# A change to a kernel

A Trainium2 kernel in raw Bass. Each change is traced through the code before it is run; then its result is given, and at the end why.

## The inputs

From the reference program:

~~~python
kernel_name = 'mk_xattn_seq_d4_seqx_r8_bc9e06'
~~~

The reference program's inputs, by name, type and shape:

~~~text
x: float32 [32, 64, 256]
ctx_2048: float32 [32, 64, 256]
mask_1x1xSxS2_fc1: float32 [1, 1, 64, 64]
mask_Bx1xSxS2_ff1: float32 [32, 1, 64, 64]
L0_xattn_w_qk: float32 [64, 64]
L0_xattn_w_v: float32 [64, 64]
L0_xattn_b_v: float32 [64]
L0_xattn_w_t: float32 [64, 64]
L0_xattn_b_t: float32 [64]
L1_xattn_ln1_s: float32 [256]
L1_xattn_ln1_b: float32 [256]
L1_xattn_w_qkv: float32 [256, 768]
L1_xattn_b_qkv: float32 [768]
L1_xattn_w_ao: float32 [256, 256]
L1_xattn_b_ao: float32 [256]
L1_xattn_ln2_s: float32 [256]
L1_xattn_ln2_b: float32 [256]
L1_xattn_w_q: float32 [256, 256]
L1_xattn_b_q: float32 [256]
L1_xattn_w_kv: float32 [256, 512]
L1_xattn_b_kv: float32 [512]
L1_xattn_w_co: float32 [256, 256]
L1_xattn_b_co: float32 [256]
L1_xattn_ln3_s: float32 [256]
L1_xattn_ln3_b: float32 [256]
L1_xattn_w1: float32 [256, 1024]
L1_xattn_b1: float32 [1024]
L1_xattn_w2: float32 [1024, 256]
L1_xattn_b2: float32 [256]
L2_xattn_ln1_s: float32 [256]
L2_xattn_ln1_b: float32 [256]
L2_xattn_w_qkv: float32 [256, 768]
L2_xattn_b_qkv: float32 [768]
L2_xattn_w_ao: float32 [256, 256]
L2_xattn_b_ao: float32 [256]
L2_xattn_ln2_s: float32 [256]
L2_xattn_ln2_b: float32 [256]
L2_xattn_w_q: float32 [256, 256]
L2_xattn_b_q: float32 [256]
L2_xattn_w_kv: float32 [256, 512]
L2_xattn_b_kv: float32 [512]
L2_xattn_w_co: float32 [256, 256]
L2_xattn_b_co: float32 [256]
L2_xattn_ln3_s: float32 [256]
L2_xattn_ln3_b: float32 [256]
L2_xattn_w1: float32 [256, 1024]
L2_xattn_b1: float32 [1024]
L2_xattn_w2: float32 [1024, 256]
L2_xattn_b2: float32 [256]
L3_xattn_ln1_w: float32 [256]
L3_xattn_ln1_b: float32 [256]
L3_xattn_ln2_w: float32 [256]
L3_xattn_ln2_b: float32 [256]
L3_xattn_maa_x: float32 [256]
L3_xattn_maa_w1: float32 [256, 160]
L3_xattn_maa_w2: float32 [5, 32, 256]
L3_xattn_maa_stack: float32 [5, 256]
L3_xattn_time_decay: float32 [256]
L3_xattn_decay_w1: float32 [256, 64]
L3_xattn_decay_w2: float32 [64, 256]
L3_xattn_faaaa: float32 [32, 8]
L3_xattn_Wr: float32 [256, 256]
L3_xattn_Wk: float32 [256, 256]
L3_xattn_Wv: float32 [256, 256]
L3_xattn_Wg: float32 [256, 256]
L3_xattn_Wo: float32 [256, 256]
L3_xattn_gn_w: float32 [256]
L3_xattn_gn_b: float32 [256]
L3_xattn_ffn_maa_k: float32 [256]
L3_xattn_ffn_maa_r: float32 [256]
L3_xattn_ffn_Wk: float32 [256, 256]
L3_xattn_ffn_Wr: float32 [256, 256]
L3_xattn_ffn_Wv: float32 [256, 256]
~~~

## The kernel

This version passes the check below. Parts that the changes do not touch are left out, as marked.

~~~python
from contextlib import ExitStack
import numpy as np
import concourse.bass as bass
from concourse import mybir
F32 = mybir.dt.float32
ALU = mybir.AluOpType
ACT = mybir.ActivationFunctionType
AX = mybir.AxisListType.X
P = 128
B, S, D = 32, 64, 256
T = B * S
NP = 4
GT = NP * P
GB = GT // S
NG = T // GT
NC = D // P
NH, HD = 16, 16
NPAIR = NH // 2
PF = 2 * HD
NR = P // PF
NPP = NPAIR // 2
VW = PF + 1
DFF = 1024
NJ = DFF // P
LAYERS = 2
TURNS = LAYERS * NG
# ... lines 27 to 30 left out
SETS = {"first": 3, "middle": 3, "last": 4}
# ... lines 32 to 40 left out
WL, WL_SETS, WL_COLS = packed(first=(("qk", 2 * D), ("v", D)), middle=(("ao", D), ("k2", D), ("v2", D), ("q2", D)),
                              last=(("co", D), ("w1", DFF)))
VL, VL_SETS, VL_COLS = packed(first=(("ln1_s", 2), ("ln1_b", 2), ("bq", 4), ("bk", 2)),
                              middle=(("ln2_s", 2), ("ln2_b", 2), ("bq2", 4), ("bk2", 2)),
                              last=(("ln3_s", 2), ("ln3_b", 2), ("b1", NJ)))
RL, RL_SETS, RL_COLS = packed(first=(("bv", D),), middle=(("bao", D), ("bv2", D), ("bco", D)), last=(("b2", D),))
# ... lines 47 to 56 left out
def build(nc, io):
    ctx = ExitStack()
    with ctx:
        def sb(name, *shape):
            return ctx.enter_context(nc.sbuf_tensor(name, [P, *shape], F32))
        ps = ctx.enter_context(nc.psum_tensor("ps", [P, 8, 512], F32))
        x_mid = nc.dram_tensor("x_mid", [T, D], F32, kind="Internal").ap()
        sem = lambda n: ctx.enter_context(nc.semaphore(n))
        ld_b, ld_c = sem("ld_b"), sem("ld_c")
        ld_set = {s: sem("ld_" + s) for s in SETS}
        sizes_b = {"self_q": (NC, GB, 2, S), "self_k": (NC, GB, NR, S), "self_v": (GB, NPP, 2 * VW)}
# ... lines 68 to 70 left out
        area = sb("area", max(sum(map(size, sizes_b.values())), sum(map(size, sizes_c.values()))))
# ... lines 72 to 78 left out
        with ExitStack() as layer_ctx:
            def sb(name, *shape):
                return layer_ctx.enter_context(nc.sbuf_tensor(name, [P, *shape], F32))
            weights |= {
                "wl": sb("wl", NC, WL_COLS), "w2": sb("w2", NJ, D), "vl": sb("vl", VL_COLS), "rl": sb("rl", RL_COLS),
# ... lines 84 to 88 left out
def load_set(w, io, layer, s):
    wl, vl, rl = (slice(*spans[s]) for spans in (WL_SETS, VL_SETS, RL_SETS))
# ... lines 91 to 104 left out
def phase_a(nc, io, ps, w, x_mid, ld_b, ld_set):
    ctx = ExitStack()
    with ctx:
# ... lines 108 to 130 left out
        def _(sp):
# ... lines 132 to 140 left out
            with sp.Fori(0, NG - 1) as it:
# ... lines 142 to 149 left out
            sp.wait_ge(out_ok, NP * NG)
            sp.dma_start(o_rows[NG - 1], x_out[:, :, :]).then_inc(stored, 16)
            sp.wait_ge(stored, 16 * NG)
        @block.gpsimd
        def _(pool):
# ... lines 155 to 158 left out
            with pool.Fori(0, NG) as it:
                pool.wait_ge(out_free, it + 1)
                for p in range(NP):
                    pool.wait_ge(gate_ok, NP * it + p + 1)
                    pool.tensor_tensor(x_out[:, p, :], x_keep[:, p, :], gate[:, p % 2, :], ALU.add).then_inc(out_ok, 1)
        @block.tensor
        def _(pe):
            pe.wait_ge(ld_w, 16 * 3)
            with pe.Fori(0, NG) as it:
# ... lines 168 to 179 left out
                def energy(p):
# ... lines 181 to 183 left out
                    for j in range(2):
                        for b in range(2):
                            h = slice(b * S, (b + 1) * S)
# ... lines 187 to 222 left out
        def _(act):
            act.wait_ge(ld_w, 16 * 3)
            with act.Fori(0, NG) as it:
# ... lines 226 to 230 left out
                def exps(p):
# ... lines 232 to 234 left out
                    for i in range(4):
                        a = act.activation(att[:, p % 2, i, :], ps[:, EN + 2 * (p % 2) + i // 2, (i % 2) * D:(i % 2 + 1) * D],
                                           ACT.Exp, bias=neg_max[:, p, i:i + 1], accum_out=row_sum[:, p, i:i + 1])
                    a.then_inc(exp_ok, 1)
                def relu(p):
# ... lines 240 to 242 left out
                    act.activation(gate[:, p % 2, :], ps[:, TPS, 0:D], ACT.Relu, bias=bt[:, 0:1]).then_inc(gate_ok, 1)
# ... lines 244 to 257 left out
        def _(dve):
            dve.wait_ge(ld_w, 16 * 3)
            with dve.Fori(0, NG) as it:
# ... lines 261 to 265 left out
                def values(p):
                    dve.wait_ge(xv_ps, NP * it + p + 1)
                    dve.tensor_tensor(xv_b[:, p % 2, :].rearrange("q (j c) -> q j c", j=2),
                                      ps[:, XV, 0:D].rearrange("q (j c) -> q j c", j=2),
                                      bv[:, :].unsqueeze(1).broadcast_to([P, 2, P]), ALU.add).then_inc(xvb_ok, 1)
# ... lines 271 to 281 left out
                def difference(p):
                    dve.wait_ge(xr_ps, NP * it + p + 1)
                    dve.tensor_scalar(col_inv[:, p % 2, :], ps[:, XR, D:2 * D], 1e-7, None, ALU.add).then_inc(eps_ok, 1)
# ... lines 285 to 293 left out
                values(0)
                for p in range(NP):
                    row_max(p)
                    scale_values(p)
                    if p + 1 < NP:
                        values(p + 1)
# ... lines 300 to 302 left out
def phase_b(nc, io, ps, w, x_mid, ld_b, ld_c, ld_set):
    ctx = ExitStack()
    with ctx:
# ... lines 306 to 309 left out
        def sems(n, name):
            return [sem(f"{name}{i + 1}") for i in range(n)]
        x_in, x_cur, x_mlp, x_out = sb("x_in", NP, D), sb("x_cur", NP, D), sb("x_mlp", NP, D), sb("x_out", NP, D)
        enc = sb("enc", NC, GT)
# ... lines 314 to 317 left out
        hT = sb("hT", NC, GT)
        qM = [w["self_q"], sb("cross_q", NC, GB, 2, S)]
        kB = [w["self_k"], sb("cross_k", NC, GB, NR, S)]
        vP = [w["self_v"], sb("cross_v", GB, NPP, 2 * VW)]
        sc = sb("sc", 2, 2, NPAIR, S)
        neg_max = sb("neg_max", 2, 2 * NPAIR)
        pT = sb("pT", 2, NPP, P)
        inv_sum, c_tok = sb("inv_sum", 2, NPAIR), sb("c_tok", 2, P)
        cT = sb("cT", 2, GT)
        pre, poly = sb("pre", 4, GT), sb("poly", 4, GT)
        act_g = sb("act_g", NJ, GT)
# ... lines 329 to 335 stand in the diff
        pT_ps, pT_ok, v_sum_ps, inv_ok, tok_ok, c_ps, c_ok = (sem(n) for n in ("pT_ps", "pT_ok", "v_sum_ps", "inv_ok", "tok_ok", "c_ps", "c_ok"))
        o_ps, res_ok = sem("o_ps"), sem("res_ok")
        hid_ps, pre_ok, sq_ok, poly_ok, arg_ok, th_ok, g_ok = (sem(n) for n in ("hid_ps", "pre_ok", "sq_ok", "poly_ok", "arg_ok", "th_ok", "g_ok"))
        m_ps, out_ok = sem("m_ps"), sem("out_ok")
        rows = x_mid.rearrange("(g p q) d -> g q p d", p=NP, q=P)
        enc_cols = io["ctxT"].rearrange("(c p) (g t) -> g p c t", p=P, g=NG)
        mask_rows = io["cross_mask"].rearrange("(g b q) k -> g q b k", b=GB, q=S)
        def weight(n, c, a=0, b=None):
            lo, hi = WL[n]
            return w["wl"][:, c, lo + a:hi if b is None else lo + b]
        def vec(n, i, f=slice(0, P)):
            return w["vl"][f, VL[n][0] + i:VL[n][0] + i + 1]
        def row(n):
            return w["rl"][:, slice(*RL[n])]
        def tile(a, n, p):
            return (2 * n + a) * NP + p
        def after(engine, semaphore, count):
            if not (isinstance(count, int) and count == 0):
# ... lines 354 to 359 stand in the diff
            def one(view, group):
                return view[bass.ds(group, 1)].rearrange("g p c t -> (g p) c t")
            def load_enc(n, src):
                sp.wait_ge(v_ps[1], 2 * n)
                sp.dma_start(enc[:, :, :], src).then_inc(ld_enc, 16)
            def load_mask(n, src):
# ... lines 366 to 368 left out
            def load_x(n, src):
                sp.wait_ge(res_ok, tile(0, n, 0) - NP)
# ... lines 371 to 379 left out
            def mark_ready(s, layer):
                sp.wait_ge(ld_set[s], 16 * SETS[s] * (layer + 1))
                sp.sem_inc(ready[s], NG)
            sp.dma_start(x_in[:, :, :], rows[0]).then_inc(ld_x, 16)
            sp.dma_start(enc[:, :, :], enc_cols[0]).then_inc(ld_enc, 16)
# ... lines 385 to 389 left out
            load_x(1, rows[1])
            with sp.Fori(0, NG - 2) as it:
                load_enc(it + 1, one(enc_cols, it + 1))
                load_mask(it + 1, one(mask_rows, it + 1))
                load_x(it + 2, one(rows, it + 2))
                store(it, one(rows, it))
# ... lines 396 to 403 stand in the diff
            mark_ready("first", 1)
# ... lines 405 to 412 stand in the diff
            load_x(n + 2, rows[1])
            store(n, rows[n])
            reload("last")
            mark_ready("last", 1)
            with sp.Fori(NG, TURNS - 2) as it:
                load_enc(it + 1, one(enc_cols, it - (NG - 1)))
                load_mask(it + 1, one(mask_rows, it - (NG - 1)))
                load_x(it + 2, one(rows, it - (NG - 2)))
                store(it, one(rows, it - NG))
            n = TURNS - 2
            load_enc(n + 1, enc_cols[NG - 1])
            load_mask(n + 1, mask_rows[NG - 1])
            store(n, rows[NG - 2])
# ... lines 426 to 428 left out
            store(TURNS - 1, rows[NG - 1])
        @block.gpsimd
        def _(pool):
            pool.wait_ge(smask_ok, 2)
            pool.wait_ge(zero_ok, N_ZERO)
            def add_bias(ln, n, p):
                if ln < 2:
                    pool.wait_ge(xc_ok[ln], NP * n + p + 1 if ln == 0 else tile(0, n, p) + 1)
                    x = (x_in, x_cur)[ln]
                    pool.tensor_tensor(x[:, p, :], x[:, p, :], row(("bao", "bco")[ln]), ALU.add).then_inc(bias_ok[ln], 1)
                else:
                    pool.wait_ge(res_ok, tile(1, n, p) + 1)
                    pool.wait_ge(out_ok, NP * n + NP)
                    pool.tensor_tensor(x_mlp[:, p, :], x_cur[:, p, :], row("b2"), ALU.add).then_inc(bias_ok[ln], 1)
            def add_mask(a, n, p):
                pool.wait_ge(mul_ok, tile(a, n, p) + 1)
# ... lines 445 to 450 left out
                pool.tensor_tensor(t, t, m, ALU.add).then_inc(add_ok, 1)
# ... lines 452 to 457 left out
            def cube(n, j):
                pool.wait_ge(poly_ok, NJ * n + j + 1)
                pool.tensor_tensor(poly[:, j % 4, :], poly[:, j % 4, :], pre[:, j % 4, :], ALU.mult).then_inc(arg_ok, 1)
            def cross(n, nxt):
                add_mask(1, n, 0)
                add_mask(1, n, 1)
                pool.wait_ge(ready["last"], n + 1)
                if nxt is not None:
                    pool.wait_ge(ready["middle"], nxt + 1)
                for p in range(NP):
# ... lines 468 to 473 left out
                    if nxt is not None:
                        if p >= 2:
                            add_mask(0, nxt, p - 2)
                        add_bias(0, nxt, p)
                if nxt is None:
                    inv_std(1, n, NP - 1)
                    add_bias(2, n, NP - 1)
                    for j in range(NJ):
                        cube(n, j)
            def self_attention(n, last):
                if last is None:
                    add_mask(0, n, 0)
                    add_mask(0, n, 1)
                    pool.wait_ge(ready["middle"], n + 1)
                    for p in range(NP):
                        add_bias(0, n, p)
                cubes = ((), (0, 1), (2, 3, 4), (5, 6)) if last is not None else ((),) * NP
                for p in range(NP):
                    if p >= 1:
                        inv_std(0, n, p - 1)
                    elif last is not None:
# ... lines 495 to 497 left out
                    if p == 0 and last is not None:
# ... lines 499 to 505 left out
                if last is not None:
                    cube(last, NJ - 1)
# ... lines 508 to 516 left out
        @block.tensor
        def _(pe):
            pe.wait_ge(ld_b, 16 * N_B_CONST)
            pe.wait_ge(zero_ok, N_ZERO)
            def project_T(name, rhs, c, done, first=0, bank=YB):
                for k in range(NC):
# ... lines 523 to 534 stand in the diff
            def norm_T(ln, n):
                for p in range(NP):
                    pe.wait_ge(xc_ok[min(ln, 1)], (NP * n if ln == 0 else tile(ln - 1, n, 0)) + p + 1)
                    for c in range(NC):
                        mm = pe.transpose(ps[:, NORM_BANK[ln] + c, p * P:(p + 1) * P], xc[:, p, c * P:(c + 1) * P], w["ident"][:, :])
                mm.then_inc(ln_ps[ln], 1)
# ... lines 541 to 546 stand in the diff
                if c == 0:
                    pe.wait_ge(h_ok[0], 2 * n + 2)
                    pe.wait_ge(ready["first"], n + 1)
                project_T("qk", hT, c, q_ps[0])
            def keys_1(n, c):
# ... lines 552 to 579 stand in the diff
                        mm = pe.matmul(ps[:, SC + b, c * D:(c + 1) * D], qM[a][:, c, 2 * p + b, :, :].rearrange("f h q -> f (h q)"),
                                       kB[a][:, c, 2 * p + b, :, :].rearrange("f r k -> f (r k)"), start=True, stop=True)
                mm.then_inc(sc_ps, 1)
            def probs_T(a, n, p):
                pe.wait_ge(exp_ok, tile(a, n, p) + 1)
                for b in range(2):
# ... lines 586 to 589 left out
            def times_v(a, n, p):
                if p == 0:
                    pe.wait_ge(v_ok[a], 2 * n + 2)
                pe.wait_ge(pT_ok, 2 * tile(a, n, p) + 2)
                after(pe, c_ok, tile(a, n, p))
                after(pe, res_ok, tile(a, n, p))
# ... lines 596 to 605 left out
            def out_project(a, n, p):
                if p == 0:
                    pe.wait_ge(ready[("middle", "last")[a]], n + 1)
                pe.wait_ge(c_ok, tile(a, n, p) + 1)
                for par in range(2):
                    mm = pe.matmul(ps[:, OUT, 0:D], cT[:, par, p * P:(p + 1) * P], weight(("ao", "co")[a], par),
                                   start=(par == 0), stop=(par == 1))
# ... lines 613 to 620 stand in the diff
            def hidden(n, j):
                if j < 2:
                    pe.wait_ge(h_ok[2], 2 * n + 2)
                else:
                    pe.wait_ge(sq_ok, NJ * n + j - 1)
                for k in range(NC):
# ... lines 627 to 640 stand in the diff
            def cross(n, nxt):
                beside = nxt is not None
                if beside:
                    first_norm_T(nxt)
                scores(1, n, 0)
                if beside:
                    queries_1(nxt, 0)
                scores(1, n, 1)
# ... lines 649 to 670 stand in the diff
                    third_norm_T(n, None)
                    hidden(n, 0)
                    hidden(n, 1)
# ... lines 674 to 680 stand in the diff
                    scores(0, n, 0)
                    scores(0, n, 1)
                for p in range(NP):
                    probs_T(0, n, p)
                    if p >= 1:
                        out_project(0, n, p - 1)
                    elif beside:
                        out_project(1, last, NP - 1)
                    if beside and p == 1:
                        third_norm_T(last, n)
# ... lines 691 to 713 stand in the diff
            for c in range(2):
                queries_1(0, c)
            for c in range(2):
# ... lines 717 to 722 stand in the diff
                self_attention(it + 1, it)
            cross(TURNS - 1, None)
        @block.scalar
        def _(act):
            act.wait_ge(ld_b, 16 * N_B_CONST)
            act.wait_ge(zero_ok, N_ZERO)
            def norm_out(ln, n):
                act.wait_ge(ready[("first", "middle", "last")[ln]], n + 1)
                act.wait_ge(ln_ps[ln], n + 1)
                for c in range(NC):
                    act.activation(hT[:, c, :], ps[:, (YB, CX, YB)[ln] + c, :], ACT.Identity, bias=vec(f"ln{ln + 1}_b", c),
                                   scale=vec(f"ln{ln + 1}_s", c)).then_inc(h_ok[ln], 1)
            def queries(a, n, c):
                act.wait_ge(q_ps[a], 2 * n + c + 1)
# ... lines 737 to 749 stand in the diff
                act.activation(t, t, ACT.Exp).then_inc(exp_ok, 1)
            def copy_pT(a, n, p):
                for b in range(2):
                    act.wait_ge(pT_ps, 2 * tile(a, n, p) + b + 1)
                    act.activation(pT[:, b, :, :].rearrange("k i q -> k (i q)"), ps[:, PT + b, :], ACT.Copy).then_inc(pT_ok, 1)
            def copy_cT(a, n, p):
# ... lines 756 to 758 left out
            def pre_square(n, j):
                act.wait_ge(hid_ps, NJ * n + j + 1)
                if j >= 4:
                    act.wait_ge(g_ok, NJ * n + j - 3)
                act.activation(pre[:, j % 4, :], ps[:, YB + j % 2, :], ACT.Identity, bias=vec("b1", j)).then_inc(pre_ok, 1)
                act.activation(poly[:, j % 4, :], ps[:, YB + j % 2, :], ACT.Square, bias=vec("b1", j)).then_inc(sq_ok, 1)
            def tanh(n, j):
                act.wait_ge(arg_ok, NJ * n + j + 1)
                t = poly[:, j % 4, :]
                act.activation(t, t, ACT.Tanh, scale=GELU_C).then_inc(th_ok, 1)
            def cross(n, nxt):
                beside = nxt is not None
                if beside:
                    norm_out(0, nxt)
                    queries(0, nxt, 0)
# ... lines 774 to 788 stand in the diff
                    pre_square(n, 0)
                    for j in range(NJ):
                        if j + 1 < NJ:
                            pre_square(n, j + 1)
                        tanh(n, j)
            def self_attention(n, last):
                beside = last is not None
                if not beside:
                    exps(0, n, 0)
                for p in range(NP):
                    if p >= 1:
                        copy_cT(0, n, p - 1)
                    elif beside:
                        copy_cT(1, last, NP - 1)
# ... lines 803 to 812 stand in the diff
                            tanh(last, 0)
                        elif p == 2:
                            pre_square(last, 2)
                            tanh(last, 1)
                            pre_square(last, 3)
                            tanh(last, 2)
                            pre_square(last, 4)
                        elif p == 3:
# ... lines 821 to 826 left out
                if beside:
                    pre_square(last, 7)
                    tanh(last, 6)
                    tanh(last, 7)
                norm_out(1, n)
# ... lines 832 to 840 stand in the diff
                self_attention(it + 1, it)
            cross(TURNS - 1, None)
        @block.vector
        def _(dve):
            for a in range(2):
                dve.memset(kB[a][:, :, :, :, :], 0.0).then_inc(zero_ok, 1)
                dve.memset(vP[a][:, :, :, :], 0.0).then_inc(zero_ok, 1)
            dve.wait_ge(zero_ok, 4)
            for a in range(2):
                for odd in range(2):
                    dve.memset(vP[a][odd * S:(odd + 1) * S, :, :, odd * VW + PF:odd * VW + VW], 1.0).then_inc(zero_ok, 1)
# ... lines 852 to 856 left out
            dve.tensor_scalar(self_add[:, :], w["self_mask"][:, :], 10000.0, -10000.0, ALU.mult, ALU.add).then_inc(smask_ok, 1)
            dve.wait_ge(smask_ok, 2)
            def stats(s, count, src, tiles):
                for p in tiles:
                    dve.bn_stats(bn[:, p, :], src[:, p, :]).then_inc(bn_ok[s], 1)
                dve.wait_ge(bn_ok[s], count + tiles[-1] + 1)
# ... lines 863 to 865 left out
                for p in tiles:
                    dve.wait_ge(mv_ok[s], count + p + 1)
                    dve.tensor_scalar(var[:, p:p + 1], mv[:, p, 1:2], EPS, None, ALU.add).then_inc(var_ok[s], 1)
            def norm(s, count, src, p):
                dve.wait_ge(rstd_ok[s], count + p + 1)
                dve.tensor_scalar(xc[:, p, :], src[:, p, :], mv[:, p, 0:1], rstd[:, p:p + 1], ALU.subtract, ALU.mult).then_inc(xc_ok[s], 1)
            def first_norm(n):
                dve.wait_ge(ld_x, 16 * n + 16)
                stats(0, NP * n, x_in, range(NP))
                if not isinstance(n, int):
# ... lines 876 to 895 stand in the diff
                dve.wait_ge(ld_mask, 32 * n + 32)
                dve.tensor_scalar(cross_mul[:, :, :], raw_mask[:, :, :], HD ** -0.5, None, ALU.mult).then_inc(cmask_ok, 1)
                dve.tensor_scalar(cross_add[:, :, :], raw_mask[:, :, :], 10000.0, -10000.0, ALU.mult, ALU.add).then_inc(cmask_ok, 1)
                dve.wait_ge(cmask_ok, 2 * n + 2)
            def mask(a, n, p):
                dve.wait_ge(sc_ps, tile(a, n, p) + 1)
                if a == 0:
                    dve.tensor_tensor(sc[:, p % 2, :, :, :].rearrange("q b i k -> q (b i) k"),
                                      ps[:, SC:SC + 2, :].rearrange("q b (i k) -> q (b i) k", k=S),
                                      self_mul[:, :].unsqueeze(1).broadcast_to([P, 2 * NPAIR, S]), ALU.mult).then_inc(mul_ok, 1)
                else:
                    dve.tensor_tensor(sc[:, p % 2, :, :, :], ps[:, SC:SC + 2, :].rearrange("q b (i k) -> q b i k", k=S),
                                      cross_mul[:, 2 * p:2 * p + 2, :].unsqueeze(2).broadcast_to([P, 2, NPAIR, S]),
                                      ALU.mult).then_inc(mul_ok, 1)
            def subtract_max(a, n, p):
                dve.wait_ge(add_ok, tile(a, n, p) + 1)
                t = sc[:, p % 2, :, :, :].rearrange("q b i k -> q (b i) k")
                dve.tensor_reduce(neg_max[:, p % 2, :], t, AX, ALU.max, negate=True).then_inc(max_ok, 1)
                dve.wait_ge(max_ok, tile(a, n, p) + 1)
                dve.tensor_tensor(t, t, neg_max[:, p % 2, :].unsqueeze(2).broadcast_to([P, 2 * NPAIR, S]), ALU.add).then_inc(sub_ok, 1)
            def normalize(a, n, p):
                dve.wait_ge(v_sum_ps, tile(a, n, p) + 1)
                pairs = ps[:, CX:CX + 2, 0:NPAIR * VW].rearrange("q b (i v) -> q b i v", v=VW)
                dve.reciprocal(inv_sum[:, :, :], pairs[:, :, :, PF:VW].rearrange("q b i v -> q b (i v)")).then_inc(inv_ok, 1)
                dve.wait_ge(inv_ok, tile(a, n, p) + 1)
                for par in range(2):
                    h = slice(par * S, (par + 1) * S)
# ... lines 923 to 926 left out
            def residual(a, n, p):
# ... lines 928 to 931 left out
                dve.tensor_tensor(x_cur[:, p, :], ps[:, OUT, 0:D], (x_in, x_cur)[a][:, p, :], ALU.add).then_inc(res_ok, 1)
                dve.wait_ge(res_ok, tile(a, n, p) + 1)
# ... lines 934 to 936 left out
            def cubic(n, j):
                dve.wait_ge(sq_ok, NJ * n + j + 1)
                t = poly[:, j % 4, :]
                dve.tensor_scalar(t, t, 0.044715, 1.0, ALU.mult, ALU.add).then_inc(poly_ok, 1)
            def gelu(n, j):
                dve.wait_ge(th_ok, NJ * n + j + 1)
                dve.scalar_tensor_tensor(act_g[:, j, :], poly[:, j % 4, :], 1.0, pre[:, j % 4, :], ALU.add, ALU.mult).then_inc(g_ok, 1)
            def result(n, p):
# ... lines 945 to 948 left out
                dve.scalar_tensor_tensor(x_out[:, p, :], ps[:, YB + p % 2, 0:D], 0.5, x_mlp[:, p, :], ALU.mult, ALU.add).then_inc(out_ok, 1)
            def cross(n, nxt):
                beside = nxt is not None
                if beside:
                    first_norm(nxt)
                mask(1, n, 0)
                mask(1, n, 1)
                subtract_max(1, n, 0)
                subtract_max(1, n, 1)
                if beside:
                    dve.wait_ge(ready["first"], nxt + 1)
                for p in range(NP):
                    if p >= 1:
# ... lines 962 to 983 stand in the diff
                    cubic(n, 0)
                    for j in range(NJ):
                        if j + 1 < NJ:
                            cubic(n, j + 1)
                        gelu(n, j)
                    for p in range(NP):
                        result(n, p)
            def self_attention(n, last):
                beside = last is not None
                if not beside:
                    mask(0, n, 0)
                    mask(0, n, 1)
                    subtract_max(0, n, 0)
                    subtract_max(0, n, 1)
                for p in range(NP):
                    if p >= 1:
# ... lines 1000 to 1006 stand in the diff
                        gelu(last, 0)
                        cubic(last, 2)
                    if beside and p == 3:
                        gelu(last, 3)
                        cubic(last, 5)
                    if p >= 1:
                        behind(0, n, p - 1)
                    elif beside:
                        behind(1, last, NP - 1)
# ... lines 1016 to 1021 stand in the diff
                        if p == 1:
                            cubic(last, 0)
                            cubic(last, 1)
                        elif p == 2:
                            cubic(last, 3)
                            gelu(last, 1)
                            gelu(last, 2)
                            cubic(last, 4)
                        elif p == 3:
                            gelu(last, 4)
                            cubic(last, 6)
# ... lines 1033 to 1054 stand in the diff
            with dve.Fori(0, TURNS - 1) as it:
                cross(it, it + 1)
                self_attention(it + 1, it)
            cross(TURNS - 1, None)
def phase_c(nc, io, ps, w, x_mid, ld_c):
    ctx = ExitStack()
    with ctx:
# ... lines 1062 to 1093 left out
        dec_ok, dexp_ok, decay_ok, k_ok, v_ok, r_ok, th_ok, gg_ok = (sem(n) for n in ("dec_ok", "dexp_ok", "decay_ok", "k_ok", "v_ok", "r_ok", "th_ok", "gg_ok"))
        ruk_ok, ruk_ps, vb_ps, kv_ok, st_ok, rs_ok, red_ps, bonus_ok, att_ok = (sem(n) for n in ("ruk_ok", "ruk_ps", "vb_ps", "kv_ok", "st_ok", "rs_ok", "red_ps", "bonus_ok", "att_ok"))
        mean_ps, dm_ok, sqr_ok, var_ps, gvar_ok, grstd_ok, nrm_ok, gn_ok, o_ok = (sem(n) for n in ("mean_ps", "dm_ok", "sqr_ok", "var_ps", "gvar_ok", "grstd_ok", "nrm_ok", "gn_ok", "o_ok"))
        o_ps, res_ok, ff_in_ok, kk_ps, relu_ok, kk_ok, rr_ps, rr_ok, ff_ps, ff_ok, out_ok = (sem(n) for n in ("o_ps", "res_ok", "ff_in_ok", "kk_ps", "relu_ok", "kk_ok", "rr_ps", "rr_ok", "ff_ps", "ff_ok", "out_ok"))
        rows = x_mid.rearrange("(g p q) d -> g q p d", p=NP, q=P)
        out_rows = io["out"].rearrange("(g p q) d -> g q p d", p=NP, q=P)
        def weight(n, c, a=0, b=None):
            lo, hi = WC[n]
            return w["wc"][:, c, lo + a:hi if b is None else lo + b]
        def vec(n, c):
            return w["vc"][:, VC[n] + c:VC[n] + c + 1]
# ... lines 1105 to 1110 left out
        def _(sp):
# ... lines 1112 to 1122 left out
            with sp.Fori(0, NG - 1) as it:
# ... lines 1124 to 1126 left out
                sp.wait_ge(res_ok, NP * it + NP)
                sp.dma_start(x_in[:, :, :], rows[bass.ds(it + 1, 1)].rearrange("g q p d -> (g q) p d")).then_inc(ld_x, 16)
                store(it)
            store(NG - 1)
        @block.gpsimd
        def _(pool):
            pool.wait_ge(const_ok, 3)
            with pool.Fori(0, NG) as it:
# ... lines 1135 to 1137 left out
                inv_std(0, slice(0, NP))
                for n in range(NMAA):
                    for c in range(NC):
                        pool.wait_ge(mix_ok, NMAA * NC * it + n * NC + c + 1)
                        t = seqs(x5[:, n % 2, c, :])
                        pool.tensor_tensor(t, t, xn[0][:, c, :, 1:S + 1], ALU.add).then_inc(x5_ok, 1)
# ... lines 1144 to 1148 left out
                for p in range(NP):
                    inv_std(1, slice(p, p + 1))
        @block.tensor
        def _(pe):
            pe.wait_ge(ld_c, 16 * N_C_CONST)
            with pe.Fori(0, NG) as it:
# ... lines 1155 to 1160 left out
                def mix(n):
                    i = ORDER[n]
                    src, first = (w["maa2a"], RMAA * i) if i < 4 else (w["maa2b"], 0)
                    f = slice(first, first + RMAA)
# ... lines 1165 to 1169 left out
                def bank_free(m):
# ... lines 1171 to 1175 left out
                    elif old <= 2:
                        pe.wait_ge(dexp_ok, NC * it + old)
                    else:
                        pe.wait_ge((k_ok, v_ok, r_ok)[(old - 3) // 2], NC * it + (old - 3) % 2 + 1)
# ... lines 1180 to 1189 left out
                for i, (rows_, bank) in enumerate(((P, MAA), (RMAA, MAA + 1))):
                    for k in range(NC):
                        mm = pe.matmul(ps[0:rows_, bank, :], weight("maa1", k, i * P, i * P + rows_), xx[:, k, :],
# ... lines 1193 to 1220 left out
                pe.wait_ge(v_ok, NC * it + NC)
# ... lines 1222 to 1239 left out
                for p in range(NP):
                    if p >= 2:
                        pe.wait_ge(res_ok, NP * it + p - 1)
# ... lines 1243 to 1265 left out
        def _(act):
            act.wait_ge(ld_c, 16 * N_C_CONST)
            act.wait_ge(const_ok, 3)
            with act.Fori(0, NG) as it:
                def norm_out(ln, scale, bias):
                    act.wait_ge(ln_ps, 2 * it + ln + 1)
                    for c in range(NC):
                        act.activation(xn[ln][:, c, :, 1:S + 1], seqs(ps[:, LN + c, :]), ACT.Identity, bias=vec(bias, c), scale=vec(scale, c)).then_inc(xn_ok, 1)
# ... lines 1274 to 1283 left out
                for c in range(NC):
                    act.wait_ge(proj_ps, OUTS * it + 2 + c)
                    act.activation(dexp[:, c, :], ps[:, PROJ + 1 + c, :], ACT.Exp, bias=vec("decay", c)).then_inc(dexp_ok, 1)
# ... lines 1287 to 1289 left out
                for dst, ok, m in ((kF, k_ok, 3), (vF, v_ok, 5), (rF, r_ok, 7)):
# ... lines 1291 to 1299 left out
                for c in range(NC):
                    act.wait_ge(var_ps, NC * it + c + 1)
                    act.activation(gn_var[:, c, :], ps[:, VAR + c, :], ACT.Ln, bias=eps[:, 0:1]).then_inc(gvar_ok, 1)
# ... lines 1303 to 1305 left out
                for c in range(NC):
                    act.wait_ge(nrm_ok, NC * it + c + 1)
                    act.activation(nrm[:, c, :], nrm[:, c, :], ACT.Identity, bias=vec("gn_b", c), scale=vec("gn_w", c)).then_inc(gn_ok, 1)
# ... lines 1309 to 1319 left out
        def _(dve):
# ... lines 1321 to 1325 left out
            with dve.Fori(0, NG) as it:
                def stats(ln, src, tiles):
# ... lines 1328 to 1334 left out
                    for p in tiles:
                        dve.wait_ge(mv_ok, n + p + 1)
                        dve.tensor_scalar(var[:, p:p + 1], mv[:, p, 1:2], EPS, None, ALU.add).then_inc(var_ok, 1)
# ... lines 1338 to 1351 left out
                for c in range(NC):
                    dve.wait_ge(sx_ok, 2 * NC * it + c + 1)
                    dve.scalar_tensor_tensor(seqs(xx[:, c, :]), seqs(sx[:, c, :]), vec("maa_x", c), xn[0][:, c, :, 1:S + 1], ALU.mult, ALU.add).then_inc(xx_ok, 1)
                for n in range(NMAA):
                    if n >= 2:
                        dve.wait_ge(proj_ps, OUTS * it + PROJ_DONE[n - 2])
                    for c in range(NC):
                        m = n * NC + c
                        dve.wait_ge(mix_ps, NMAA * NC * it + m + 1)
                        dve.scalar_tensor_tensor(x5[:, n % 2, c, :], ps[:, MIX + m % 4, :], vec(f"st{ORDER[n]}", c), sx[:, c, :], ALU.add, ALU.mult).then_inc(mix_ok, 1)
                for c in range(NC):
                    dve.wait_ge(r_ok, NC * it + c + 1)
                    dve.wait_ge(k_ok, NC * it + c + 1)
                    dve.scalar_tensor_tensor(ruk[:, c, :], rF[:, c, :], vec("u", c), kF[:, c, :], ALU.mult, ALU.mult).then_inc(ruk_ok, 1)
# ... lines 1366 to 1368 left out
                def scan(n):
# ... lines 1370 to 1372 left out
                    dve.tensor_tensor_scan(st[:, n % 3, :], decay[:, n // RS, :, :].rearrange("f b t -> f (b t)"),
                                           kv[:, n, :, :].rearrange("f b t -> f (b t)"), 0.0, ALU.mult, ALU.add).then_inc(st_ok, 1)
# ... lines 1375 to 1381 left out
                for c in range(NC):
                    dve.wait_ge(th_ok, NC * it + c + 1)
                    dve.scalar_tensor_tensor(gg[:, c, :], th[:, c, :], 1.0, ps[:, PROJ + (9 + c) % 4, :], ALU.add, ALU.mult).then_inc(gg_ok, 1)
# ... lines 1385 to 1387 left out
                for c in range(NC):
                    dve.wait_ge(bonus_ok, NC * it + c + 1)
                    dve.wait_ge(red_ps, NS * it + (c + 1) * RS)
                    dve.tensor_tensor(att[:, c, :], ps[:, RED + c, :], ruk[:, c, :], ALU.add).then_inc(att_ok, 1)
# ... lines 1392 to 1400 left out
                def residual(p):
                    dve.wait_ge(o_ps, NP * it + p + 1)
                    dve.tensor_tensor(x_cur[:, p, :], ps[:, OUT + p % 2, 0:D], x_in[:, p, :], ALU.add).then_inc(res_ok, 1)
                    dve.wait_ge(res_ok, NP * it + p + 1)
# ... lines 1405 to 1411 left out
                for i, mixer in enumerate(("fmk", "fmr")):
                    for c in range(NC):
                        dve.wait_ge(sx_ok, 2 * NC * it + NC + c + 1)
                        dve.scalar_tensor_tensor(seqs(x5[:, i, c, :]), seqs(sx[:, c, :]), vec(mixer, c), xn[1][:, c, :, 1:S + 1], ALU.mult, ALU.add).then_inc(ff_in_ok, 1)
                dve.wait_ge(out_free, it + 1)
                for p in range(NP):
                    dve.wait_ge(ff_ps, NP * it + p + 1)
                    dve.wait_ge(rr_ok, NP * it + p + 1)
                    dve.scalar_tensor_tensor(ff[:, p % 2, :], rr[:, p, :], 1.0, ps[:, FF + p % 2, 0:D], ALU.add, ALU.mult).then_inc(ff_ok, 1)
                    dve.wait_ge(ff_ok, NP * it + p + 1)
                    dve.scalar_tensor_tensor(x_out[:, p, :], ff[:, p % 2, :], 0.5, x_cur[:, p, :], ALU.mult, ALU.add).then_inc(out_ok, 1)
def kernel(**inputs):
# ... lines 1424 to 1457 left out
    for n in ("L1_xattn_", "L2_xattn_"):
        g = lambda k: a[n + k]
        wl.append(np.concatenate([g("w_qkv")[:, 0:2 * D], by(PF, g("w_qkv")[:, 2 * D:]), by(HD, g("w_ao").T).T, g("w_kv")[:, 0:D],
                                  by(PF, g("w_kv")[:, D:]), g("w_q"), by(HD, g("w_co").T).T, g("w1")], 1))
# ... lines 1462 to 1465 left out
        rl.append(np.concatenate([by(PF, g("b_qkv")[2 * D:]), g("b_ao"), by(PF, g("b_kv")[D:]), g("b_co"), g("b2")]))
# ... lines 1467 to 1475 left out
    s0 = ctx3[:, 2:2 + RS, :].reshape(NG, GB, NC, P, RS)
    lay["s0"] = s0.transpose(0, 3, 2, 4, 1).reshape(NG, P, NC * RS * GB)
    lay["prev"] = ctx3[:, 0:2, :].reshape(NG, GB, 2, NC, P).transpose(0, 4, 2, 3, 1).reshape(NG, P, 2 * NC * GB)
# ... lines 1479 to 1495 left out
~~~

## The check

Each version is built for the chip and then run in the instruction-level simulator with its race detector on. The run must end, and the outputs must be finite and agree with the reference within bounds. A version can fail by a data race, a semaphore race, a deadlock, NaN or inf, wrong values, a read of memory that it has not written, or a refusal by the build. The simulator fills memory that was never written with NaN and refuses most reads of bytes that still belong to an earlier tile.

## Change 1, to the kernel above

~~~diff
--- before.py
+++ after.py
@@ -329,7 +329,7 @@
         ld_x, ld_enc, ld_mask, stored, out_free = (sem(n) for n in ("ld_x", "ld_enc", "ld_mask", "stored", "out_free"))
         ready = {n: sem("ready_" + n) for n in SETS}
         zero_ok, smask_ok, cmask_ok = sem("zero_ok"), sem("smask_ok"), sem("cmask_ok")
-        q_ps, q_ok, k_ps, k_low_ok, k_high_ok, v_ps, v_ok = (sems(2, n) for n in ("q_ps", "q_ok", "k_ps", "k_low_ok", "k_high_ok", "v_ps", "v_ok"))
+        q_ps, q_ok, k_ps, k_ok, v_ps, v_ok = (sems(2, n) for n in ("q_ps", "q_ok", "k_ps", "k_ok", "v_ps", "v_ok"))
         bn_ok, mv_ok, var_ok, rstd_ok, xc_ok = (sems(2, n) for n in ("bn_ok", "mv_ok", "var_ok", "rstd_ok", "xc_ok"))
         ln_ps, h_ok, bias_ok = sems(3, "ln_ps"), sems(3, "h_ok"), sems(3, "bias_ok")
         sc_ps, mul_ok, add_ok, max_ok, sub_ok, exp_ok = (sem(n) for n in ("sc_ps", "mul_ok", "add_ok", "max_ok", "sub_ok", "exp_ok"))
@@ -354,6 +354,7 @@
                 engine.wait_ge(semaphore, count)
         SC, PT, CX, YB = 0, 2, 4, 6
         CT, OUT = CX, CX + 1
+        V2_BANK = (YB, SC + 1)
         block = ctx.enter_context(nc.Block())
         @block.sync
         def _(sp):
@@ -396,8 +397,8 @@
             n = NG - 2
             load_enc(n + 1, enc_cols[n + 1])
             load_mask(n + 1, mask_rows[n + 1])
-            sp.wait_ge(q_ok[0], 4 * NG)
-            sp.wait_ge(v_ok[0], 2 * NG)
+            for done, count in ((q_ok, 4), (k_ok, 2), (v_ok, 2)):
+                sp.wait_ge(done[0], count * NG)
             reload("first")
             load_x(n + 2, rows[0])
             store(n, rows[n])
@@ -405,8 +406,8 @@
             n = NG - 1
             load_enc(n + 1, enc_cols[0])
             load_mask(n + 1, mask_rows[0])
-            sp.wait_ge(q_ok[1], 4 * NG)
-            sp.wait_ge(v_ok[1], 2 * NG)
+            for done, count in ((q_ok, 4), (k_ok, 2), (v_ok, 2)):
+                sp.wait_ge(done[1], count * NG)
             sp.wait_ge(bias_ok[1], NP * NG)
             reload("middle")
             mark_ready("middle", 1)
@@ -523,12 +524,12 @@
                     mm = pe.matmul(ps[:, bank + c, :], weight(name, k, first + c * P, first + (c + 1) * P), rhs[:, k, :],
                                    start=(k == 0), stop=(k == NC - 1))
                 mm.then_inc(done, 1)
-            def project_v(name, lhs, half, done):
+            def project_v(name, lhs, half, done, bank):
                 for b in range(GB // 2):
                     t = (half * GB // 2 + b) * S
                     for odd in range(2):
                         for k in range(NC):
-                            mm = pe.matmul(ps[odd * S:(odd + 1) * S, YB + half, b * P:(b + 1) * P], lhs[:, k, t:t + S],
+                            mm = pe.matmul(ps[odd * S:(odd + 1) * S, bank, b * P:(b + 1) * P], lhs[:, k, t:t + S],
                                            weight(name, k, odd * P, (odd + 1) * P), start=(k == 0), stop=(k == NC - 1))
                 mm.then_inc(done, 1)
             NORM_BANK = (YB, CX, YB)
@@ -541,6 +542,7 @@
             def first_norm_T(n):
                 if not isinstance(n, int):
                     pe.wait_ge(out_ok, NP * n)
+                after(pe, k_ok[1], 2 * n)
                 after(pe, v_ok[1], 2 * n)
                 norm_T(0, n)
             def queries_1(n, c):
@@ -552,28 +554,29 @@
                 pe.wait_ge(q_ok[0], 4 * n + 2 * c + 2)
                 project_T("qk", hT, c, k_ps[0], first=D)
             def values_1(n, half):
-                pe.wait_ge((k_low_ok, k_high_ok)[half][0], n + 1)
-                project_v("v", hT, half, v_ps[0])
-            def keys_2(n, c, last):
+                pe.wait_ge(k_ok[0], 2 * n + half + 1)
+                project_v("v", hT, half, v_ps[0], YB + half)
+            def keys_2(n, c):
                 if c == 0:
                     pe.wait_ge(ld_enc, 16 * n + 16)
                     pe.wait_ge(ready["middle"], n + 1)
-                if c == 0 or last is None:
-                    pe.wait_ge(v_ok[0], 2 * n + c + 1)
-                else:
-                    pe.wait_ge(sq_ok, NJ * last + NJ)
+                pe.wait_ge(v_ok[0], 2 * n + c + 1)
                 project_T("k2", enc, c, k_ps[1])
             def values_2(n, half):
-                pe.wait_ge((k_low_ok, k_high_ok)[half][1], n + 1)
-                project_v("v2", enc, half, v_ps[1])
+                if half == 0:
+                    pe.wait_ge(k_ok[1], 2 * n + 1)
+                else:
+                    pe.wait_ge(mul_ok, tile(1, n, 0))
+                project_v("v2", enc, half, v_ps[1], V2_BANK[half])
             def queries_2(n, c):
                 pe.wait_ge(h_ok[1], 2 * n + 2)
                 project_T("q2", hT, c, q_ps[1], bank=PT)
             def scores(a, n, p):
                 if p == 0:
                     pe.wait_ge(q_ok[a], 4 * n + 4)
-                    pe.wait_ge(k_low_ok[a], n + 1)
-                    pe.wait_ge(k_high_ok[a], n + 1)
+                    pe.wait_ge(k_ok[a], 2 * n + 2)
+                    if a == 1:
+                        pe.wait_ge(v_ok[1], 2 * n + 2)
                 after(pe, mul_ok, tile(a, n, p))
                 for b in range(2):
                     for c in range(NC):
@@ -613,8 +616,8 @@
                 mm.then_inc(o_ps, 1)
             def third_norm_T(n, nxt):
                 if nxt is not None:
-                    pe.wait_ge(k_low_ok[1], nxt + 1)
-                    pe.wait_ge(v_ok[0], 2 * nxt + 2)
+                    pe.wait_ge(v_ok[1], 2 * nxt + 1)
+                    pe.wait_ge(k_ok[1], 2 * nxt + 2)
                 else:
                     pe.wait_ge(out_ok, NP * n + NP)
                 norm_T(2, n)
@@ -627,14 +630,14 @@
                     mm = pe.matmul(ps[:, YB + j % 2, :], weight("w1", k, j * P, (j + 1) * P), hT[:, k, :],
                                    start=(k == 0), stop=(k == NC - 1))
                 mm.then_inc(hid_ps, 1)
-            def mlp_out(n, p, nxt):
+            def mlp_out(n, p):
                 if p == 0:
-                    pe.wait_ge(g_ok, NJ * n + NJ)
-                if p >= 2:
+                    pe.wait_ge(sq_ok, NJ * n + NJ - 1)
+                elif p >= 2:
                     pe.wait_ge(out_ok, NP * n + NP + p - 1)
-                elif nxt is not None:
-                    pe.wait_ge(v_ok[1], 2 * nxt + p + 1)
                 for j in range(NJ):
+                    if p == 0:
+                        pe.wait_ge(g_ok, NJ * n + j + 1)
                     mm = pe.matmul(ps[:, YB + p % 2, 0:D], act_g[:, j, p * P:(p + 1) * P], w["w2"][:, j, :],
                                    start=(j == 0), stop=(j == NJ - 1))
                 mm.then_inc(m_ps, 1)
@@ -649,22 +652,18 @@
                 if beside:
                     queries_1(nxt, 1)
                     keys_1(nxt, 0)
+                    keys_1(nxt, 1)
                 for p in range(NP):
                     probs_T(1, n, p)
                     if p >= 1:
                         out_project(1, n, p - 1)
                     if p + 2 < NP:
                         scores(1, n, p + 2)
-                    elif beside and p + 2 == NP:
-                        scores(0, nxt, 0)
+                    elif beside:
+                        scores(0, nxt, p + 2 - NP)
                     times_v(1, n, p)
                     if beside:
-                        if p == 0:
-                            keys_1(nxt, 1)
-                        elif p + 1 < NP:
-                            values_1(nxt, p - 1)
-                        else:
-                            scores(0, nxt, 1)
+                        (values_1, values_1, keys_2, keys_2)[p](nxt, p % 2)
                     result_T(1, n, p)
                 if not beside:
                     out_project(1, n, NP - 1)
@@ -674,7 +673,7 @@
                     for j in range(2, NJ):
                         hidden(n, j)
                     for p in range(NP):
-                        mlp_out(n, p, None)
+                        mlp_out(n, p)
             def self_attention(n, last):
                 beside = last is not None
                 if not beside:
@@ -691,23 +690,21 @@
                     if p + 2 < NP:
                         scores(0, n, p + 2)
                     times_v(0, n, p)
-                    if p == 0:
-                        keys_2(n, 0, last)
-                    elif beside:
-                        for j in ((0, 1, 2), (3, 4, 5), (6, 7))[p - 1]:
+                    if beside:
+                        for j in ((), (0, 1, 2), (3, 4, 5, 6), (7,))[p]:
                             hidden(last, j)
+                    if p % 3 == 0:
+                        values_2(n, p // 3)
                     result_T(0, n, p)
-                keys_2(n, 1, last)
                 out_project(0, n, NP - 1)
-                values_2(n, 0)
-                values_2(n, 1)
                 if beside:
-                    mlp_out(last, 0, n)
-                    mlp_out(last, 1, n)
+                    mlp_out(last, 0)
+                    mlp_out(last, 1)
+                pe.wait_ge(res_ok, tile(0, n, NP))
                 norm_T(1, n)
                 if beside:
-                    mlp_out(last, 2, n)
-                    mlp_out(last, 3, n)
+                    mlp_out(last, 2)
+                    mlp_out(last, 3)
                 queries_2(n, 0)
                 queries_2(n, 1)
             first_norm_T(0)
@@ -717,6 +714,8 @@
                 keys_1(0, c)
             for half in range(2):
                 values_1(0, half)
+            for c in range(2):
+                keys_2(0, c)
             self_attention(0, None)
             with pe.Fori(0, TURNS - 1) as it:
                 cross(it, it + 1)
@@ -737,13 +736,13 @@
                 for par in range(2):
                     act.activation(qM[a][:, c, :, par, :], ps[:, (YB, PT)[a] + c, :].rearrange("f (b q) -> f b q", q=S), ACT.Identity,
                                    bias=vec(("bq", "bq2")[a], 2 * c + par), scale=w["parity"][:, par:par + 1]).then_inc(q_ok[a], 1)
-            def keys_low(a, n):
-                act.wait_ge(k_ps[a], 2 * n + 1)
+            def keys(a, n, c):
+                act.wait_ge(k_ps[a], 2 * n + c + 1)
                 for r in range(NR):
                     f = slice(r * PF, (r + 1) * PF)
-                    op = act.activation(kB[a][f, 0, :, r, :], ps[f, YB, :].rearrange("f (b k) -> f b k", k=S), ACT.Identity,
-                                        bias=vec(("bk", "bk2")[a], 0, f))
-                op.then_inc(k_low_ok[a], 1)
+                    op = act.activation(kB[a][f, c, :, r, :], ps[f, YB + c, :].rearrange("f (b k) -> f b k", k=S), ACT.Identity,
+                                        bias=vec(("bk", "bk2")[a], c, f))
+                op.then_inc(k_ok[a], 1)
             def exps(a, n, p):
                 act.wait_ge(sub_ok, tile(a, n, p) + 1)
                 t = sc[:, p % 2, :, :, :].rearrange("q b i k -> q (b i k)")
@@ -774,15 +773,18 @@
                     queries(0, nxt, 1)
                 exps(1, n, 0)
                 if beside:
-                    keys_low(0, nxt)
+                    keys(0, nxt, 0)
                 for p in range(NP):
                     if p >= 1:
                         copy_cT(1, n, p - 1)
                     copy_pT(1, n, p)
+                    if beside and p == 0:
+                        keys(0, nxt, 1)
                     if p + 1 < NP:
                         exps(1, n, p + 1)
                     elif beside:
                         exps(0, nxt, 0)
+                        keys(1, nxt, 0)
                 if not beside:
                     copy_cT(1, n, NP - 1)
                     norm_out(2, n)
@@ -803,10 +805,10 @@
                     copy_pT(0, n, p)
                     if p + 1 < NP:
                         exps(0, n, p + 1)
-                    if p == 0:
-                        keys_low(1, n)
                     if beside:
-                        if p == 1:
+                        if p == 0:
+                            keys(1, n, 1)
+                        elif p == 1:
                             norm_out(2, last)
                             pre_square(last, 0)
                             pre_square(last, 1)
@@ -832,9 +834,12 @@
                 queries(1, n, 0)
                 queries(1, n, 1)
             norm_out(0, 0)
+            act.wait_ge(ready["middle"], 1)
             queries(0, 0, 0)
             queries(0, 0, 1)
-            keys_low(0, 0)
+            for a in range(2):
+                for c in range(2):
+                    keys(a, 0, c)
             self_attention(0, None)
             with act.Fori(0, TURNS - 1) as it:
                 cross(it, it + 1)
@@ -876,20 +881,13 @@
                     dve.wait_ge(ln_ps[1], n)
                 for p in range(NP):
                     norm(0, NP * n, x_in, p)
-            def keys_high(a, n):
-                dve.wait_ge(k_ps[a], 2 * n + 2)
-                for r in range(NR):
-                    f = slice(r * PF, (r + 1) * PF)
-                    op = dve.tensor_scalar(kB[a][f, 1, :, r, :], ps[f, YB + 1, :].rearrange("f (b k) -> f b k", k=S),
-                                           vec(("bk", "bk2")[a], 1, f), None, ALU.add)
-                op.then_inc(k_high_ok[a], 1)
             def values(a, n, half):
                 dve.wait_ge(v_ps[a], 2 * n + half + 1)
                 for odd in range(2):
                     h = slice(odd * S, (odd + 1) * S)
                     r = row(("bv", "bv2")[a])[h, odd * P:(odd + 1) * P]
                     op = dve.tensor_tensor(vP[a][h, 4 * half:4 * half + 4, :, odd * VW:odd * VW + PF],
-                                           ps[h, YB + half, :].rearrange("k (b i e) -> k b i e", b=4, e=PF),
+                                           ps[h, (YB + half, V2_BANK[half])[a], :].rearrange("k (b i e) -> k b i e", b=4, e=PF),
                                            r.rearrange("k (i e) -> k i e", e=PF).unsqueeze(1).broadcast_to([S, 4, NPP, PF]), ALU.add)
                 op.then_inc(v_ok[a], 1)
             def cross_masks(n):
@@ -962,22 +960,17 @@
                         residual(1, n, p - 1)
                     if p + 2 < NP:
                         mask(1, n, p + 2)
-                    elif beside and p + 2 == NP:
-                        mask(0, nxt, 0)
-                    if beside and p == 1:
-                        keys_high(0, nxt)
-                    elif beside and p >= 2:
-                        values(0, nxt, p - 2)
+                    elif beside:
+                        mask(0, nxt, p + 2 - NP)
+                    if beside and 1 <= p <= 2:
+                        values(0, nxt, p - 1)
                     if p >= 1:
                         behind(1, n, p - 1)
                     normalize(1, n, p)
                     if p + 2 < NP:
                         subtract_max(1, n, p + 2)
                     elif beside:
-                        if p + 2 == NP:
-                            subtract_max(0, nxt, 0)
-                        else:
-                            mask(0, nxt, 1)
+                        subtract_max(0, nxt, p + 2 - NP)
                 if not beside:
                     residual(1, n, NP - 1)
                     behind(1, n, NP - 1)
@@ -1000,7 +993,6 @@
                         residual(0, n, p - 1)
                     elif beside:
                         residual(1, last, NP - 1)
-                        subtract_max(0, n, 1)
                     if p + 2 < NP:
                         mask(0, n, p + 2)
                     if beside and p == 2:
@@ -1016,6 +1008,8 @@
                     normalize(0, n, p)
                     if p == 0:
                         cross_masks(n)
+                        dve.wait_ge(ready["middle"], n + 1)
+                        values(1, n, 0)
                     if p + 2 < NP:
                         subtract_max(0, n, p + 2)
                     if beside:
@@ -1033,22 +1027,17 @@
                             gelu(last, 5)
                 if beside:
                     cubic(last, 7)
+                    gelu(last, 6)
                 residual(0, n, NP - 1)
-                if beside:
-                    gelu(last, 6)
-                dve.wait_ge(ready["middle"], n + 1)
-                keys_high(1, n)
                 if beside:
                     gelu(last, 7)
                 behind(0, n, NP - 1)
-                values(1, n, 0)
                 values(1, n, 1)
                 if beside:
                     for p in range(NP):
                         result(last, p)
             dve.wait_ge(ready["first"], 1)
             first_norm(0)
-            keys_high(0, 0)
             values(0, 0, 0)
             values(0, 0, 1)
             self_attention(0, None)
~~~

### Trace

**1. Hunks in order.**
- Semaphores: `k_low_ok` and `k_high_ok` become `k_ok[a]`.
- `V2_BANK = (6, 1)` is added.
- SP waits on `q_ok`, `k_ok` and `v_ok` before reloading "first" and "middle".
- `project_v` takes a bank.
- `first_norm_T` gains a `k_ok[1]` wait.
- `values_1`, `keys_2`, `values_2`, `scores`, `third_norm_T` and `mlp_out` get new waits.
- PE `cross`: `keys_1` c=1 moves before the loop, `scores(0,nxt,1)` moves ahead of `times_v`, and `keys_2` moves in from self attention.
- PE `self_attention`: hidden blocks regroup, `values_2` runs at p=0 and p=3, and a `res_ok` wait precedes `norm_T(1)`.
- PE prologue gains `keys_2`.
- ACT: `keys(a,n,c)` does both halves, and the prologue waits for "middle".
- DVE: `keys_high` is gone, `values(1,n,0)` moves to p=0, masks and maxima move up, and `gelu(6)` precedes the last residual.

**2. Banks 6 and 7 through a middle trip.** With n=1, nxt=2, PE writes in this order.
- `norm_T(0,2)` follows `out_ok`, `k_ok[1]`>=4 and `v_ok[1]`>=4.
- `queries_1` follows `h_ok[0]`>=6.
- `keys_1(2,c)` follows `q_ok[0]`>=8+2c+2.
- `values_1(2,half)` follows `k_ok[0]`>=5+half, raised once ACT has read bank 6+half.
- `keys_2(2,c)` follows `v_ok[0]`>=5+c, raised by DVE's read of bank 6+c.
- `values_2(2,0)` writes bank 6 after `k_ok[1]`>=5.
- `third_norm_T` waits `v_ok[1]`>=5 (bank 6) and `k_ok[1]`>=6 (bank 7).

In each step the waits cover the last reader of each bank it writes.

**3. The MLP in the same banks.** Does `mlp_out` p=0 overwrite bank 6 too early? Its last hidden block there is j=6. `sq_ok >= NJ*n+7` means squares 0 to 6 are finished, and ACT is strict FIFO. For p=1, bank 7 held j=7. The `g_ok` waits inside p=0 reach `NJ*n+8`; gelu 7 comes after tanh 7, which comes after square 7. Blocks p=2 and 3 keep `out_ok`. The per-j `g_ok` wait covers each `act_g[:, j]`.

**4. Bank 1.** `values_2(n,1)` waits `mul_ok >= tile(1,n,0)` = 8n+4, so all four self masks have read banks 0 and 1. No scores are issued between there and `scores(1,n,0)`, which now waits `v_ok[1] >= 2n+2`. DVE's `values` reads `(YB + half, V2_BANK[half])[a]`: bank 1 for a=1, half=1, matching the writer. Both 64-row halves lie in separate quadrants, and each start/stop group ends before the next begins, so clearing written-bits does no harm.

**5. Banks 4 and 5.** `norm_T(1,n)` overwrites OUT, bank 5. Could residual 3 still be reading it? `res_ok >= tile(0,n,4)` = 8n+4 includes that residual. Bank 4's last `copy_cT` precedes `out_project(0,n,3)` through `c_ok`.

**6. SBUF overwrites.**
- `keys(1,nxt,0)` rewrites `kB[1]` during `cross(n)`. It waits `k_ps[1]` from `keys_2(nxt,0)` at p=2; `scores(1,n,3)` was issued at p=1, and the Trainium skill's TensorE page says matmuls start and complete in program order. The reads are finished.
- `vP[1]` is rewritten after `v_ps[1]`, issued after `times_v(1,n,3)`.
- Mask (0,nxt,1) rewrites `sc` slot 1. `scores(0,nxt,1)` follows `probs_T(1,n,3)`, so `sc_ps` covers the slot's reader. Slot 0 likewise follows `probs_T(1,n,2)`.
- `enc` for n+1 loads after `v_ps[1] >= 2(n+1)`; its last reader is `values_2(n,1)`.
- `hT` rewritten by `norm_out(1,n)` follows `ln_ps[1]`, behind `hidden(last,7)`.

**7. Waiting cycles in `cross`.** PE reaches `scores(0,nxt,0)` at p=2 needing `k_ok[0]`=2nxt+2; ACT gives it at p=0, fed by `keys_1(nxt,1)` before the loop. `scores(0,nxt,1)` needs mask (0,nxt,0), done by DVE at p=2. `keys_2(nxt,0)` needs values half 0 from DVE p=1, and `keys_2(nxt,1)` needs half 1 from DVE p=2. ACT's `keys(1,nxt,0)` at p=3 needs only PE's p=2. DVE's `subtract_max(0,nxt,1)` needs the pool's p=3 `add_mask`. Part of that pool trip is left out; the printed DVE code performs residual 2 and the mask before waiting. No printed line closes a cycle.

**8. Waiting cycles in self attention.** At p=0 PE issues `values_2(n,0)` before `result_T`, and DVE normalizes before `values(1,n,0)`. At p=1 `third_norm_T` needs `keys(1,n,1)`, done by ACT at p=0. At p=2 the added `hidden(6)` needs square 4. ACT p=2 reaches it after tanh 2, which needs cubic 2; DVE issues that at the start of p=2. Square 4 also needs gelu 0, likewise there. None needs `result_T(0,n,2)`, still behind `hidden(6)`. At p=3 `hidden(7)` needs square 5, whose hidden block exists since p=2. `cubic(7)` precedes `gelu(6)`, so the pool's last cube can run, and `gelu(6)` needs tanh 6, which does not depend on the later residual.

**9. Layer switch.** `keys_2(NG,0)`, inside `cross(NG-1,NG)`, needs `ready["middle"] >= NG+1`. SP reloads after `q_ok[1]`=4NG, `k_ok[1]`=2NG, `v_ok[1]`=2NG and `bias_ok[1]`=4NG. The first three complete in or just after `self_attention(NG-1)`. For the fourth, the pool's placement of `add_bias(1,...)` is unprinted; yet the pool itself waits `ready["middle"] >= nxt+1` before its loop in `cross`, unchanged, so those adds must already precede it. SP's earlier `store(NG-2)` needs results from `self_attention(NG-1)`. `load_enc(NG)` precedes the reload. `ao`, `ln2`, `bk2` and `bv2` have no readers left by those counts. "first" is guarded likewise, now including `bk`.

**10. Prologue and last trip.** PE issues keys, values, then `keys_2(0,c)` after `v_ok[0]`>=c+1. ACT runs `keys(0,0,c)` then `keys(1,0,c)`, the same order. `values_2(0,0)` needs `k_ok[1]`>=1, and `first_norm_T(1)` needs 2 and 2. `cross(TURNS-1, None)` issues no key or value work. `ready["middle"]` at turn 0 is raised in left-out lines, but `out_project(0,0,0)` already depends on it.

**11. Legality.** ACT reads PSUM and writes 32-partition slices of `kB` starting at 0/32/64/96. `vec("bk",c,f)` stays within two columns, with fp32 throughout.

**12. Weighing.** The riskiest new access is value half 1 in score bank 1, closed by `mul_ok >= tile(1,n,0)` before and `v_ok[1] >= 2n+2` in `scores` after. The residual risk is a pool ordering in unprinted lines. The forecast is a pass.

Verdict before the run: it passes the check (chance of passing: 88 in 100).

### Result

The version passed the check.

## Why change 1 passed

A near version failed with a data race:

~~~text
PsumBankConflict: PSUM bank conflict (core 0): DVE READ(ps) and the earlier PE WRITE(ps) both use PSUM bank 5, partitions 0-31, and nothing orders them: the earlier instruction is PE instruction #458 and engine DVE is only synchronized with PE instructions through #452.
Prior Instruction I-1112 :  PE Matmult out=[dt.float32@ps_set+2816:[[4096, 128], [1, 128]]] in=[dt.float32@ident_set:[[128, 128], [1, 128]], dt.float32@b_xc_set+640:[[1024, 128], [1, 128]]] start_tensor_calc=True stop_tensor_calc=True is_transpose=True tile_size=(128, 128) tile_position=(0, 0) 
[cut]
~~~

From that version to this one:

~~~diff
--- before.py
+++ after.py
@@ -632,5 +632,7 @@
                 mm.then_inc(hid_ps, 1)
             def mlp_out(n, p):
-                if p >= 2:
+                if p == 0:
+                    pe.wait_ge(sq_ok, NJ * n + NJ - 1)
+                elif p >= 2:
                     pe.wait_ge(out_ok, NP * n + NP + p - 1)
                 for j in range(NJ):
@@ -699,4 +701,5 @@
                     mlp_out(last, 0)
                     mlp_out(last, 1)
+                pe.wait_ge(res_ok, tile(0, n, NP))
                 norm_T(1, n)
                 if beside:
~~~

The weak place is PSUM bank 5. `OUT = CX + 1` makes it the bank that `residual(0, n, 3)` reads, and `norm_T(1, n)` transposes into banks 4 and 5. Its only own wait, on `xc_ok[1]`, releases the transposes tile by tile: tiles 0 to 2 can be ready while DVE still has residual 3 to read.

Before the change, `values_2(n, 1)` waited on `k_high_ok[1]`, which DVE raised in `keys_high(1, n)` after `residual(0, n, NP - 1)`. That wait went with `keys_high`. With a previous turn beside it, `mlp_out` p=0 still waits for gelu 7, queued on DVE after that residual. `self_attention(0, None)` has neither.

The near version's message fits that turn: output offset 2816 = 5*512 + 256 is bank 5, column 256, and source offset 640 = 2*256 + 128 is tile 2, c=1. The DVE read is likely residual 3; the message does not name it. `pe.wait_ge(res_ok, tile(0, n, NP))`, a count of 8n+4, now orders it.

The other differing line, `sq_ok >= NJ*n+7`, keeps `mlp_out` p=0 off bank 6 until ACT has read hidden block 6; its absence alone was not run. The deciding rule, no unordered use of one bank and quadrant by two engines, comes from the message, and the Trainium skill's PSUM page states the same hazard.

On a chip. No chip run of this version is shown, and a pass in the simulator leaves that open.

The trace in hindsight. The forecast was right. Step 5 decided it, asking whether residual 3 could still read bank 5 and closing it with `res_ok` at 8n+4; step 3 closed bank 6. Step 5 did not note that gelu 7 already covers turns with an MLP beside them, so the new wait is essential in `self_attention(0, None)`. Steps 7 and 9 lean on left-out pool lines and step 8 on ACT's left-out p=3 lines; the result settles those doubts for the simulated run.

To carry over. When a change removes a producer block, such as a key copy on DVE, list what its semaphore also ordered by queue position, and check that each PSUM bank reuse is still ordered, especially in the first turn, where waits belonging to overlapped work are absent.
